# A change to a kernel

A Trainium2 kernel in raw Bass. Each change is traced through the code before it is run; then its result is given, and at the end why.

## The inputs

From the reference program:

~~~python
kernel_name = 'mk_seq_preln_d1_jaxref_r4_b75da5'
~~~

The reference program's inputs, by name, type and shape:

~~~text
L0_attn_x: float32 [4, 2048, 256]
L0_attn_Wq: float32 [256, 256]
L0_attn_bq: float32 [256]
L0_attn_Wk: float32 [256, 256]
L0_attn_bk: float32 [256]
L0_attn_Wv: float32 [256, 256]
L0_attn_bv: float32 [256]
L0_attn_Wo: float32 [256, 256]
L0_attn_bo: float32 [256]
L0_attn_prior_lambda: float32 []
L0_ffn_wqkv: float32 [2, 256, 1536]
L0_ffn_q_scale: float32 [2, 64]
L0_ffn_k_scale: float32 [2, 64]
L0_ffn_wo: float32 [2, 512, 256]
L0_ffn_ln_g: float32 [2, 256]
L0_ffn_ln_b: float32 [2, 256]
L0_ffn_w1: float32 [2, 256, 1364]
L0_ffn_b1: float32 [2, 1364]
L0_ffn_w2: float32 [2, 682, 256]
L0_ffn_b2: float32 [2, 256]
~~~

## The kernel

This version passes the check below. Parts that the changes do not touch are left out, as marked.

~~~python
from contextlib import ExitStack
import numpy as np
import concourse.bass as bass
from concourse import mybir
F32 = mybir.dt.float32
BF16 = mybir.dt.bfloat16
F32R = mybir.dt.float32r
ALU = mybir.AluOpType
ACT = mybir.ActivationFunctionType
X = mybir.AxisListType.X
NB, L, D = 4, 2048, 256
# ... lines 12 to 17 stand in the diff
WIDE0 = 512
QPART = [0, 1, 2, 0, 1, 0]
KPART = [0, 0, 0, 1, 1, 2]
class Queue:
    def __init__(self, eng):
        self.eng, self.seen = eng, {}
    def wait_ge(self, sem, value):
        if self.seen.get(sem, 0) < value:
            self.eng.wait_ge(sem, value)
            self.seen[sem] = value
class Count:
    def __init__(self, sem):
        self.sem, self.n = sem, 0
    def on(self, inst, by=1):
        inst.then_inc(self.sem, by)
        self.n += by
        return self.n
class Phase:
    def __init__(self, nc, tag):
        self.nc, self.tag, self.ctx, self.held = nc, tag, ExitStack(), []
    def sem(self, name):
        self.held.append(self.nc.alloc_semaphore(f"{self.tag}_{name}"))
        return self.held[-1]
# ... lines 41 to 44 left out
    def sems(self, name, n):
        return [self.sem(f"{name}{i}") for i in range(n)]
    def sb(self, name, shape, dt=F32):
        return self.ctx.enter_context(self.nc.sbuf_tensor(f"{self.tag}_{name}", shape, dt))
    def ps(self, name, shape, dt=F32):
        return self.ctx.enter_context(self.nc.psum_tensor(f"{self.tag}_{name}", shape, dt))
def prior():
    i, c = np.arange(32, dtype=np.float32)[:, None], np.arange(WIN, dtype=np.float32)[None, :]
    delta = np.abs(c - np.float32(BAND) - i)
    g = np.zeros_like(delta)
    for p, w, s in ((1.0, 0.8, 0.5), (30.0, 0.4, 2.0)):
        g = g + np.float32(w) * np.exp(-(delta - np.float32(p)) ** 2 / np.float32(2.0 * s * s))
# ... lines 57 to 71 left out
LEAD = W + 3
# ... lines 73 to 124 left out
def attention_tables(units):
# ... lines 126 to 148 left out
    for half in range(2):
# ... lines 150 to 162 left out
    after, todo, later = None, [], []
    for n in range(-LEAD, NS + 1):
        todo, later = later, []
        g1, qb = divmod(n + LEAD, W)
# ... lines 167 to 196 left out
def attention(nc, xs, x1, a):
    ph = Phase(nc, "a")
    sb = ph.sb
# ... lines 200 to 211 left out
    bias = {n: sb("b" + n, [128, 2]) for n in "qk"}
    brow = {n: sb("r" + n, [128, D]) for n in "vo"}
    ident = sb("ident", [128, 128])
    identb = sb("identb", [128, 128], BF16)
# ... lines 216 to 218 left out
    gw = sb("gw", [128, 512 + WIDE0 + 128])
# ... lines 220 to 222 left out
    junk = sb("junk", [128, 512], BF16)
# ... lines 224 to 226 left out
    nh = sb("nh", [128, 4])
# ... lines 228 to 231 left out
    mx = [sb(f"mx{i}", [128, W, 4]) for i in range(2)]
    nm, r1 = sb("nm", [128, W]), sb("r1", [128, W])
    pk = sb("pk", [128, 3, W], BF16)
    row = sb("row", [48, 128], BF16)
    rc = sb("rc", [128, 4, 4])
# ... lines 237 to 239 left out
    banks = [x[:, :] for x in bank] + [wide[i][:, c:c + 512] for i in range(2) for c in (0, 512)]
# ... lines 241 to 243 left out
    where = {c: k for k, c in enumerate(chunks)}
# ... lines 245 to 248 left out
    s_wide, s_exp = ph.sems("wide", 2), ph.sems("exp", 2)
# ... lines 250 to 252 left out
    s_ve, s_rstd, s_norm = ph.sem("ve"), ph.sem("rstd"), ph.sem("normed")
    s_pk, s_x1r, s_xs = ph.sem("pk"), ph.sem("x1_ready"), ph.sem("xs_normed")
    s_dve, s_setup, s_nh, s_ones = ph.sem("dve_step"), ph.sem("setup"), ph.sem("nh"), ph.sem("ones")
# ... lines 256 to 263 left out
    def tensor(eng):
# ... lines 265 to 272 left out
        def turned(what):
            _, b, j, half = what
# ... lines 275 to 286 left out
        def project(what):
            _, b, c, j, n = what
            bk, full = claim(what)
            src = hT_in(what, ("turned", b, j, 1))
# ... lines 291 to 293 left out
        def values(what):
            _, b, j, half = what
            bk, full = claim(what)
            src = hT_in(what, ("turned", b, j, 1))
# ... lines 298 to 311 left out
        def out_project(what):
            _, b, w0 = what
            bk, full = claim(what)
            src = hT_in(what, ("out_T", b, w0))
# ... lines 316 to 321 left out
        def pass1(n, c):
            g, qb = divmod(n + LEAD, W)
            if g < NB * HA:
# ... lines 325 to 327 left out
                eng.matmul(bk, qp[s][0:96, qb * 128:qb * 128 + 128], kp[s][0:96, c * 512:c * 512 + 512], start=True, stop=True).then_inc(full, 1)
        def pass2(n, u):
# ... lines 330 to 334 left out
            if n:
                pe.wait_ge(s_exp[u], n)
# ... lines 337 to 359 left out
        def pv(n):
# ... lines 361 to 366 left out
            for u in halves_of(n):
                pe.wait_ge(s_exp[u], n + 1)
# ... lines 369 to 374 left out
        def rows_T(what):
# ... lines 376 to 378 left out
            eng.transpose(bk.bitcast(BF16)[0:48, 0:128], pk[:, :, :].rearrange("p a b -> p (a b)"), identb[:, :]).then_inc(full, 1)
# ... lines 380 to 389 left out
        pe.wait_ge(s_nh, 2)
# ... lines 391 to 409 left out
    def scalar(eng):
# ... lines 411 to 415 left out
        def turned(what):
            half = what[3]
# ... lines 418 to 422 left out
        def out_T(what):
# ... lines 424 to 427 left out
            eng.activation(hT[ver[what] % 2][:, :, o:o + 256], banks[i].rearrange("p (c n) -> p c n", c=2), ACT.Copy).then_inc(s_free[i], 1)
        def project(what):
# ... lines 430 to 436 left out
            eng.activation(tmp[(m - 1) % 2][:, :], banks[i], ACT.Identity, bias=bias[n][:, c:c + 1]).then_inc(s_whole, 1)
            eng.activation(stage[(m - 1) % 2][:, 0, :], banks[i], ACT.Identity, bias=bias[n][:, c:c + 1]).then_inc(s_free[i], 1)
        def pass2(n, u):
            if 0 <= n < NS:
# ... lines 441 to 443 left out
                eng.activation(pr[(2 * n + u) % NP][:, :], wide[u][:, :], ACT.Exp, scale=0.25).then_inc(s_exp[u], 1)
# ... lines 445 to 464 left out
    def vector(eng):
# ... lines 466 to 468 left out
        def stats(what):
            _, b, j = what
            src = xc_of((b, "v", j))
# ... lines 472 to 478 left out
            eng.tensor_scalar(ve[:, :], mv[:, 4 * j:4 * j + 4, 1], EPS, None, ALU.add).then_inc(s_ve, 1)
        def normal(what):
            _, b, j, half = what
# ... lines 482 to 487 left out
            t.then_inc(s_norm, 1)
        def values(what):
            _, b, j, half = what
# ... lines 491 to 494 left out
            for w in range(2):
                t = eng.tensor_tensor(v[b % 2][:, 4 * j + 2 * half + w, :, 0:DA], banks[i][:, w * D:w * D + D].rearrange("p (h d) -> p h d", d=DA),
                                      brow["v"][:, :].rearrange("p (h d) -> p h d", d=DA), ALU.add)
            t.then_inc(s_free[i], 1)
        def out_project(what):
# ... lines 500 to 506 left out
            eng.tensor_tensor(x2, banks[i].rearrange("p (w d) -> p w d", d=D), x2, ALU.add).then_inc(s_free[i], 1)
            dve.wait_ge(s_free[i], k)
            eng.tensor_tensor(x2, x2, brow["o"][:, :].unsqueeze(1).to_broadcast([128, 2, D]), ALU.add).then_inc(s_x1r, 1)
# ... lines 510 to 517 left out
            eng.tensor_scalar(ve[:, 0:2], mv2[:, i0:i0 + 2, 1], EPS, None, ALU.add).then_inc(s_ve, 1)
        def second(what):
# ... lines 520 to 522 left out
            for w in range(2):
                t = eng.tensor_scalar(xs[:, b * W + w0 + w, :], xc_of(chunk(what))[:, i0 + w, :], mv2[:, i0 + w, 0:1], rs2[:, i0 + w:i0 + w + 1],
                                      ALU.subtract, ALU.mult)
            t.then_inc(s_xs, 1)
        def pass1(n, c):
            g, qb = divmod(n + LEAD, W)
            if g >= NB * HA:
                return
            i, k = slot["p1", g, qb, c]
            dve.wait_ge(s_full[i], k)
            o = 512 * c - 128 * qb
            if -512 - BAND < o < 128 + BAND:
# ... lines 535 to 541 stand in the diff
            if (qb, c) == (W - 1, 3):
                dve.wait_ge(s_free[i], k)
                dve.wait_ge(s_dve, step.on(eng.tensor_reduce(nm[:, :], mx[g % 2][:, :, :], X, ALU.max, negate=True)))
                if g:
                    i, k = slot["rows", g - 1]
                    dve.wait_ge(s_full[i], k)
                dve.wait_ge(s_dve, step.on(eng.tensor_copy(pk[:, 0, :], nm[:, :])))
                dve.wait_ge(s_dve, step.on(eng.tensor_tensor(r1[:, :], nm[:, :], pk[:, 0, :], ALU.subtract)))
                dve.wait_ge(s_dve, step.on(eng.tensor_copy(pk[:, 1, :], r1[:, :])))
                eng.tensor_tensor(pk[:, 2, :], r1[:, :], pk[:, 1, :], ALU.subtract).then_inc(s_pk, 1)
        def rows_T(what):
# ... lines 553 to 557 left out
            eng.tensor_copy(row[:, :], banks[i].bitcast(BF16)[0:48, 0:128]).then_inc(s_free[i], 1)
        def finish_T(what):
# ... lines 560 to 562 left out
            z = banks[i].rearrange("p (s j e) -> p s j e", s=4, j=4)
# ... lines 564 to 567 left out
            t = step.on(eng.reciprocal(rc[:, :, :], z[:, :, :, DA]))
# ... lines 569 to 572 left out
            eng.tensor_tensor(at[:, :, h * DA:h * DA + DA].rearrange("p (j s) d -> p s j d", s=4), z[:, :, :, 0:DA],
                              rc[:, :, :].unsqueeze(3).to_broadcast([128, 4, 4, DA]), ALU.mult).then_inc(s_free[i], 1)
# ... lines 575 to 579 left out
        for half in range(2):
            normal(("turned", 0, 0, half))
        dve.wait_ge(s_const, CONST)
        for j in range(4):
# ... lines 584 to 587 left out
            if j == 1:
                eng.tensor_copy(identb[:, :], ident[:, :])
                eng.tensor_copy(sel[:, :], self32[:, :]).then_inc(s_setup, 1)
                dve.wait_ge(s_dve, step.on(eng.tensor_scalar(lam4[:, :], lam[:, :], 4.0, None, ALU.mult)))
                eng.tensor_scalar(gw[:, :], gw[:, :], lam4[:, :], None, ALU.mult).then_inc(s_setup, 1)
                dve.wait_ge(s_dve, step.on(eng.tensor_scalar(gt[:, :], gt[:, :], lam4[0:96, :], None, ALU.mult)))
# ... lines 594 to 605 left out
        after = norm = None
# ... lines 607 to 636 left out
    def gpsimd(eng):
        pool = Queue(eng)
        n_ve = [0]
        def rstd(dst, n):
            n_ve[0] += 1
            pool.wait_ge(s_ve, n_ve[0])
            eng.tensor_tensor(dst, ve[:, 0:n], nh[:, 0:n], ALU.pow).then_inc(s_rstd, 1)
# ... lines 644 to 656 left out
        eng.memset(nh[:, :], -0.5).then_inc(s_nh, 1)
        for i in range(2):
            t = eng.memset(v[i][:, :, :, DA:DA + 1], 1.0)
        t.then_inc(s_nh, 1)
        pool.wait_ge(s_nh, 1)
# ... lines 662 to 668 left out
        after = None
# ... lines 670 to 684 left out
    def sync(eng):
        sp = Queue(eng)
# ... lines 687 to 691 left out
        def turned(what):
            _, b, j, half = what
            if half == 1:
                i, k = slot[what]
                if where[b, "v", j] + 2 < len(chunks):
                    sp.wait_ge(s_full[i], k)
                load(where[b, "v", j] + 2)
        def project(what):
            _, b, c, j, n = what
            m = count["proj"][what]
            sp.wait_ge(s_lo, m)
            eng.dma_start(parts[n][b, c, :, :, j * 512:j * 512 + 512].rearrange("t p n -> p t n"), stage[(m - 1) % 2][:, :, :]).then_inc(s_part[(m - 1) % 2], 16)
        def pack(g):
# ... lines 705 to 707 left out
            sp.wait_ge(s_part[0], 16 * ((m + 1) // 2))
            sp.wait_ge(s_part[1], 16 * (m // 2))
            if g > 2:
                sp.wait_ge(s_wide[1], (g - 2) * W)
            for n, dst, order in (("q", qp[s], QPART), ("k", kp[s], KPART)):
                for j, p in enumerate(order):
                    eng.dma_start(dst[16 * j:16 * j + 16, :], parts[n][b, h // 8, p, r0:r0 + 16, :]).then_inc(s_pack[s], 16)
        def rows_T(what):
# ... lines 716 to 718 left out
            sp.wait_ge(s_free[i], k)
            if g > 2:
                sp.wait_ge(s_wide[1], (g - 2) * W)
            for p in range(3):
                eng.dma_start(qp[s][96 + p:97 + p, :], row[16 * p:16 * p + 16, :]).then_inc(s_row[s], 16)
        def store(what):
            _, b, w0 = what
            n_xs[0] += 1
            if w0 % 4 == 2:
                k = where[b, "o", w0 // 4]
                sp.wait_ge(s_x1r, n_xs[0])
                eng.dma_start(x1[b, (w0 - 2) * 128:(w0 + 2) * 128, :].rearrange("(w p) d -> p w d", p=128), xc[k % 2][:, :, :]).then_inc(s_x1[k % 2], 16)
        def second(what):
            _, b, w0 = what
            if w0 % 4 == 2:
                k = where[b, "o", w0 // 4]
                n_st = sum(1 for c in chunks[:k + 1] if c[1] == "o" and where[c] % 2 == k % 2)
                if k + 2 < len(chunks):
                    sp.wait_ge(s_x1[k % 2], 16 * n_st)
                    sp.wait_ge(s_xs, b * 8 + w0 // 2 + 1)
# ... lines 739 to 743 left out
        for n in "qk":
            eng.dma_start(bias[n][:, :], a["b" + n]).then_inc(s_const, 16)
# ... lines 746 to 750 left out
        eng.dma_start(gw[:, :], a["wide"]).then_inc(s_const, 16)
        eng.dma_start(ident[:, :], a["ident"]).then_inc(s_const, 16)
# ... lines 753 to 759 left out
        after = norm = None
# ... lines 761 to 785 left out
        for s in range(2):
            sp.wait_ge(s_x1[s], 16 * sum(1 for c in chunks if c[1] == "o" and where[c] % 2 == s))
    with nc.Block() as block:
        block.tensor(tensor)
        block.scalar(scalar)
        block.vector(vector)
        block.gpsimd(gpsimd)
# ... lines 793 to 799 stand in the diff
def rotary():
    half = np.arange(0, DL, 2, dtype=np.float32)
    inv = np.float32(1.0) / np.float32(10000.0) ** (half / np.float32(DL))
    t = np.arange(L, dtype=np.float32)
    f = t[:, None] * inv[None, :]
    f = np.concatenate([f, f], 1)
    base = (half + np.float32(0.4 * DL)) / np.float32(1.4 * DL)
    power = (t - np.float32(L // 2)) / np.float32(64.0)
    s = base[None, :] ** power[:, None]
# ... lines 809 to 820 stand in the diff
    t = 4 * g
    up = xs[:, t:t + 4, 128:256]
    for p, n in ROUNDS:
        eng.dma_start(dst[p + 1:p + 1 + n, :, :], up[p:p + n, :, :]).then_inc(sem, 16)
    o = int(t % W == 0)
    eng.dma_start(dst[0:1, o:4, :], xs[127:128, t - 1 + o:t + 3, 128:256]).then_inc(sem, 16)
def local_layer(nc, xs, layer, a):
    ph = Phase(nc, f"l{layer}")
    sb = ph.sb
    wq = [sb(f"wqkv{i}", [128, 2, 3 * HL * DL], F32R) for i in range(2)]
# ... lines 831 to 838 stand in the diff
    qk = sb("qk", [128, 2, HL, DL])
# ... lines 840 to 846 stand in the diff
    v = [sb(f"v{i}", [128, HL * DL]) for i in range(5)]
    p = [sb(f"p{i}", [128, HL, 2, 128]) for i in range(2)]
# ... lines 849 to 854 stand in the diff
    R = [ph.ps(f"R{i}", [128, 512]) for i in range(2)]
    O = ph.ps("O", [128, 512])
    stage = [x[:, :, :, :].rearrange("p a h d -> p a (h d)") for x in (t1[0], t2)]
# ... lines 858 to 866 stand in the diff
    s_qs, s_ks = ph.sems("q_stacked", 2), ph.sems("k_stacked", 3)
    s_max, s_exp, s_rc, s_norm, s_half = (ph.sem(n) for n in ("max", "exp", "recip", "normed", "out_half"))
    s_pc, s_oh, s_ol, s_res = (ph.sem(n) for n in ("pT_copied", "o_hi", "o_lo", "res"))
    s_prod, s_sqr, s_ss, s_inv, s_rot, s_ready, s_table = (ph.sem(n) for n in ("products", "sq_summed", "ss", "inverse", "rotated", "ready", "table"))
    n_zero = sum(1 for g in range(NT // 4) if 4 * g % W == 0)
    def place(t, k):
        return 1 - k if t % W and t % 3 == 0 else k
    def pos(t, pair):
        return 4 * t + pair + 1
    def zero_rows(g):
        return sum(1 for k in range(g + 1) if 4 * k % W == 0)
    def tensor(eng):
        pe = Queue(eng)
        def x_T(t):
            g = t // 4
            src = [xs[:, t, 0:128], sh[g % 2][:, t % 4, :]]
            pe.wait_ge(s_ident, 16)
            pe.wait_ge(s_z, zero_rows(g))
            pe.wait_ge(s_sh[g % 2], SHIFT * (g // 2 + 1))
            if t:
                pe.wait_ge(s_v, t)
            for c in range(2):
                m = eng.transpose(G[0][:, c * 128:c * 128 + 128], src[c], ident[:, :])
            m.then_inc(s_xT, 1)
        def qkv(t, n):
# ... lines 892 to 900 left out
            for x, z in PASSES:
                for c in range(2):
                    m = eng.matmul(G[n % 2][:, :], hT[x][:, c * 128:c * 128 + 128], wq[z][:, c, n * 512:n * 512 + 512], start=i == 0, stop=i == 5)
# ... lines 904 to 910 stand in the diff
                pe.wait_ge(s_kl, t)
            for i in range(4):
                m = eng.transpose(T[:, i * 128:i * 128 + 128], t1[t % 2][:, n, 2 * i:2 * i + 2, :].rearrange("p h d -> p (h d)"), ident[:, :])
            m.then_inc(s_qkT, 1)
# ... lines 915 to 926 stand in the diff
            step = slots[-1] - slots[0] or 1
            for x in (kh, kl):
# ... lines 929 to 935 stand in the diff
            pe.wait_ge(s_norm, pos(t, pair))
            if pos(t, pair) > 2:
                pe.wait_ge(s_pc, pos(t, pair) - 2)
            for h in range(2):
                for k in ([0, 1] if t % W else [1]):
                    m = eng.transpose(r[:, (2 * k + h) * 128:(2 * k + h) * 128 + 128], p[t % 2][:, 2 * pair + h, place(t, k), :], ident[:, :])
            m.then_inc(s_pT, 1)
        def pv(t, pair):
            w = t % W
            pe.wait_ge(s_pc, pos(t, pair))
# ... lines 946 to 948 left out
            for k in ([0, 1] if w else [1]):
                for h in range(2):
                    hh = 2 * pair + h
                    m = eng.matmul(O[64 * h:64 * h + 64, pair * 128:pair * 128 + 128], v[(t - 1 + k) % 5][:, hh * DL:hh * DL + DL], pT[pair][:, k, h, :],
                                   start=k == 0 or w == 0, stop=k == 1, skip_group_check=True)
            m.then_inc(s_pv, 1)
        def out(t):
# ... lines 956 to 960 left out
            for c in range(4):
                eng.matmul(G[1][:, :], oT[0][:, c * 128:c * 128 + 128], wo[:, c, :, :].rearrange("p z n -> p (z n)"),
                           start=c == 0, stop=True, skip_group_check=True)
            for c in range(4):
                m = eng.matmul(G[1][:, 0:D], oT[1][:, c * 128:c * 128 + 128], wo[:, c, 0, :], start=False, stop=True, skip_group_check=True)
            m.then_inc(s_out, 1)
        def on(f, t, *args):
            if 0 <= t < NT:
                f(t, *args)
# ... lines 970 to 988 left out
    def scalar(eng):
# ... lines 990 to 1006 left out
        def squares(t):
            act.wait_ge(s_qk, 2 * t + 2)
            act.wait_ge(s_mask, 1)
# ... lines 1010 to 1021 left out
        def sim(t, pair):
            w, s = t % W, S[pair % 2]
            z = s[:, :].rearrange("p (h k n) -> p h k n", h=2, k=2)
            act.wait_ge(s_max, pos(t, pair))
            if t > 1:
                act.wait_ge(s_pT, 4 * (t - 2) + pair + 1)
            for h in range(2):
# ... lines 1029 to 1035 stand in the diff
            act.wait_ge(s_pT, pos(t, pair))
            if t:
                act.wait_ge(s_pv, pos(t - 1, pair))
            eng.activation(pT[pair][:, :, :, :].rearrange("p k h n -> p (k h n)")[:, lo:512], R[pair % 2][:, lo:512], ACT.Copy).then_inc(s_pc, 1)
# ... lines 1040 to 1044 left out
        def on(f, t, *args):
            if 0 <= t < NT:
                f(t, *args)
# ... lines 1048 to 1071 left out
    def vector(eng):
        dve = Queue(eng)
        def x_lo(t):
            h = hT
            dve.wait_ge(s_xh, t + 1)
            eng.tensor_tensor(h[1][:, :], G[0][:, 0:256], h[0][:, :].bitcast(F32), ALU.subtract).then_inc(s_xl, 1)
# ... lines 1078 to 1084 stand in the diff
                dve.wait_ge(s_qkT, 2 * (t - 2) + 2)
            eng.tensor_tensor(t1[s][:, :, :, :], qk[:, :, :, :], tb[:, :, 0, :].unsqueeze(2).to_broadcast([128, 2, HL, DL]), ALU.mult)
        def rotate_half(t, i):
            tb = tab[t % 3]
            if t:
                dve.wait_ge(s_rot, t)
            m = eng.tensor_tensor(t2[:, :, :, 32 * i:32 * i + 32], qk[:, :, :, 32 - 32 * i:64 - 32 * i],
                                  tb[:, :, 1, 32 * i:32 * i + 32].unsqueeze(2).to_broadcast([128, 2, HL, 32]), ALU.mult)
            if i:
                m.then_inc(s_prod, 1)
        def lengths(t):
            s = t % 2
            dve.wait_ge(s_sq, t + 1)
            eng.tensor_reduce(ss[s][:, :], sq[:, :, :, :].rearrange("p a h d -> p (a h) d"), X, ALU.add).then_inc(s_sqr, 1)
# ... lines 1099 to 1109 stand in the diff
            if t:
                if n:
                    dve.wait_ge(s_ks[(t - 1) % 3], 96 * ((t - 1) // 3 + 1))
                else:
                    dve.wait_ge(s_qs[(t - 1) % 2], 64 * ((t - 1) // 2 + 1))
            eng.tensor_tensor(d[1][:, :, :].rearrange("p a n -> p (a n)"), T[:, :], d[0][:, :, :].rearrange("p a n -> p (a n)").bitcast(F32),
                              ALU.subtract).then_inc(lo, 1)
        def sim(t, pair):
# ... lines 1118 to 1131 stand in the diff
            eng.tensor_tensor(o[1][:, :], O[:, :], o[0][:, :].bitcast(F32), ALU.subtract).then_inc(s_ol, 1)
        def out(t):
            dve.wait_ge(s_out, t + 1)
            dve.wait_ge(s_sh[t // 4 % 2], SHIFT * (t // 8 + 1))
            if (t + 1) % W:
                g = (t + 1) // 4
                dve.wait_ge(s_sh[g % 2], SHIFT * (g // 2 + 1))
            eng.tensor_tensor(xs[:, t, :], G[1][:, 0:D], xs[:, t, :], ALU.add).then_inc(s_half, 1)
            dve.wait_ge(s_half, t + 1)
            eng.tensor_tensor(xs[:, t, :], G[1][:, D:2 * D], xs[:, t, :], ALU.add).then_inc(s_res, 1)
# ... lines 1142 to 1153 stand in the diff
        m.then_inc(s_kT0, 1)
        for n in range(NT + 4):
            if n == 0:
# ... lines 1157 to 1168 stand in the diff
            on(rotate_half, n, 0)
            on(sim, n - 2, 0)
            on(rotate_half, n, 1)
# ... lines 1172 to 1184 stand in the diff
            if g < NT // 4 and 4 * g % W == 0:
                if g > 1:
                    pool.wait_ge(s_xT, 4 * (g - 2) + 4)
                eng.memset(sh[g % 2][0:1, 0, :], 0.0).then_inc(s_z, 1)
        def scale_table(t):
            pool.wait_ge(s_tab[t % 3], 16 * (t // 3 + 1))
            pool.wait_ge(s_cw, 48)
            eng.tensor_tensor(tab[t % 3][:, :, :, :], tab[t % 3][:, :, :, :], qsc[:, :, :, :], ALU.mult).then_inc(s_table, 1)
        def lengths(t):
            s = t % 2
# ... lines 1195 to 1206 stand in the diff
                f(t, *args)
        zero_row(0)
        eng.memset(nh[:, :], -0.5).then_inc(s_nh, 1)
        pool.wait_ge(s_nh, 1)
        scale_table(0)
        for n in range(NT + 4):
            if n % 4 == 0:
# ... lines 1214 to 1220 stand in the diff
        def load_wqkv(n):
            eng.dma_start(stage[n % 2], a["wqkv"][layer, :, n * 512:n * 512 + 512].rearrange("(c p) n -> p c n", p=128)).then_inc(s_cq[n % 2], 16)
# ... lines 1223 to 1229 stand in the diff
                sp.wait_ge(s_sim, 4 * (t - 2) + 4)
            for h in range(2):
                rows = slice(64 * h, 64 * h + 64)
                if n:
                    s = t % 3
                    for r in range(2):
                        eng.dma_start(kh[64 * r:64 * r + 64, h, s, :, :].bitcast(F32), kT[0][rows, :, :].bitcast(F32)).then_inc(s_ks[s], 16)
# ... lines 1237 to 1240 left out
        eng.dma_start(ident[:, :], a["ident"]).then_inc(s_ident, 16)
        shift_in(eng, xs, sh[0], s_sh[0], 0)
# ... lines 1243 to 1245 left out
        load_table(1)
        eng.dma_start(qsc[:, :, :, :].rearrange("p a b d -> p (a b d)"), a["qsc"][layer].partition_broadcast(128)).then_inc(s_cw, 16)
        eng.dma_start(mask32, a["causal"]).then_inc(s_cw, 16)
# ... lines 1249 to 1254 stand in the diff
                if g > 1:
                    sp.wait_ge(s_xT, 4 * (g - 2) + 4)
                shift_in(eng, xs, sh[g % 2], s_sh[g % 2], g)
# ... lines 1258 to 1263 stand in the diff
        block.tensor(tensor)
        block.scalar(scalar)
        block.vector(vector)
# ... lines 1267 to 1269 left out
def feed_forward(nc, xs, layer, last, x1, y, s_y, a):
    ph = Phase(nc, f"f{layer}")
    sb = ph.sb
# ... lines 1273 to 1278 left out
    ident = sb("ident", [128, 128])
    nh = sb("nh", [128, 4])
    sh = [sb(f"sh{i}", [128, 4, 128]) for i in range(3)]
# ... lines 1282 to 1293 left out
    s_sh, s_z, s_x = ph.sems("sh", 3), ph.sem("zero_row"), ph.sems("x", 2)
    s_ident, s_c1, s_cw, s_nh = ph.sem("ident"), ph.sem("c1"), ph.sem("cw"), ph.sem("nh")
    s_w1h, s_w1l, s_w2h, s_w2l = ph.sem("w1_hi"), ph.sem("w1_lo"), ph.sem("w2_hi"), ph.sem("w2_lo")
    s_bias, s_b1 = ph.sem("bias"), ph.sem("b1")
    s_st, s_ve, s_rs, s_norm, s_T, s_hh, s_hl = (ph.sem(n) for n in ("stats", "var", "rstd", "normed", "turned", "h_hi", "h_lo"))
    s_gate, s_val, s_gelu, s_uf, s_uh, s_ul = (ph.sem(n) for n in ("gate", "value", "gelu", "uf", "u_hi", "u_lo"))
    s_Y, s_add, s_res, s_all = (ph.sem(n) for n in ("Y", "Y_added", "res", "res_all"))
# ... lines 1301 to 1304 left out
    def tensor(eng):
        pe = Queue(eng)
        def turned(g, i):
            pe.wait_ge(s_ident, 16)
            pe.wait_ge(s_norm, 4 * g + i + 1)
# ... lines 1310 to 1357 left out
    def scalar(eng):
# ... lines 1359 to 1365 left out
        def hidden(g, j):
# ... lines 1367 to 1372 left out
            eng.activation(gg[j % 2][:, :], F[2 * (j % 2) + 1][0:FW, :], ACT.Gelu, bias=b1[:, FC + j:FC + j + 1]).then_inc(s_gelu, 1)
# ... lines 1374 to 1379 left out
        for c in range(2):
            eng.activation(w1[0][:, c, :], r1[:, c, :], ACT.Copy, scale=lg[:, c:c + 1]).then_inc(s_w1h, 1)
# ... lines 1382 to 1390 left out
    def vector(eng):
        dve = Queue(eng)
        def statistics(g, i):
# ... lines 1394 to 1397 left out
            dve.wait_ge(s_sh[g % 3], SHIFT * (g // 3 + 1))
            dve.wait_ge(s_z, zero_rows(g))
            eng.bn_stats(st[:, 1, :], sh[g % 3][:, i, :]).then_inc(s_st, 1)
            dve.wait_ge(s_st, 2 * t + 1)
            eng.bn_aggr(mv[s][:, i, :], st[:, :, :].rearrange("p a b -> p (a b)")).then_inc(s_st, 1)
            if i == 3:
                dve.wait_ge(s_st, 2 * t + 2)
                eng.tensor_scalar(ve[s][:, :, 0], mv[s][:, :, 1], EPS, None, ALU.add).then_inc(s_ve, 1)
        def normal(g, i):
# ... lines 1407 to 1412 left out
            n.then_inc(s_norm, 1)
# ... lines 1414 to 1417 left out
        def hidden(g, j):
# ... lines 1419 to 1422 left out
            eng.scalar_tensor_tensor(uf[j % 2][:, :], F[2 * (j % 2)][0:FW, :], b1[:, j:j + 1], gg[j % 2][:, :], ALU.add, ALU.mult).then_inc(s_uf, 1)
            dve.wait_ge(s_uh, k + 1)
            eng.tensor_tensor(d[1][:, :], uf[j % 2][:, :], d[0][:, :].bitcast(F32), ALU.subtract).then_inc(s_ul, 1)
        def out(g, i):
            t = 4 * g + i
            dve.wait_ge(s_Y, t + 1)
            dve.wait_ge(s_sh[g % 3], SHIFT * (g // 3 + 1))
            if (t + 1) % W:
                n = (t + 1) // 4
                dve.wait_ge(s_sh[n % 3], SHIFT * (n // 3 + 1))
            eng.tensor_tensor(xs[:, t, :], Y[i % 2][:, 0:D], xs[:, t, :], ALU.add).then_inc(s_add, 1)
            dve.wait_ge(s_add, t + 1)
            dve.wait_ge(s_cw, 32)
            eng.tensor_tensor(xs[:, t, :], xs[:, t, :], b2[:, :], ALU.add).then_inc(s_res, 1)
# ... lines 1437 to 1442 left out
        for c in range(2):
            dve.wait_ge(s_w1h, c + 1)
            eng.scalar_tensor_tensor(w1[1][:, c, :], r1[:, c, :], lg[:, c:c + 1], w1[0][:, c, :].bitcast(F32), ALU.mult, ALU.subtract).then_inc(s_w1l, 1)
        dve.wait_ge(s_bias, 1)
        eng.tensor_tensor(b1[:, :], F[3][0:FW, 0:2 * FC], b1[:, :], ALU.add).then_inc(s_b1, 1)
# ... lines 1448 to 1465 left out
    def gpsimd(eng):
        pool = Queue(eng)
        def zero_row(g):
            if g < NG and 4 * g % W == 0:
                if g > 2:
                    pool.wait_ge(s_norm, 4 * (g - 3) + 4)
                eng.memset(sh[g % 3][0:1, 0, :], 0.0).then_inc(s_z, 1)
        def rstd(g):
            s = g % 2
            pool.wait_ge(s_ve, g + 1)
            eng.tensor_tensor(rs[s][:, :, 0], ve[s][:, :, 0], nh[:, :], ALU.pow).then_inc(s_rs, 1)
# ... lines 1477 to 1492 left out
    def sync(eng):
        sp = Queue(eng)
# ... lines 1495 to 1529 left out
def program(nc, a, y):
    x1 = nc.dram_tensor("x1", [NB, L, D], F32, kind="Internal").ap()
    with nc.sbuf_tensor("xs", [128, NT, D], F32) as xs, nc.semaphore("stored") as s_y:
        attention(nc, xs, x1, a)
        for layer in range(2):
# ... lines 1535 to 1562 left out
~~~

## The check

Each version is built for the chip and then run in the instruction-level simulator with its race detector on. The run must end, and the outputs must be finite and agree with the reference within bounds. A version can fail by a data race, a semaphore race, a deadlock, NaN or inf, wrong values, a read of memory that it has not written, or a refusal by the build. The simulator fills memory that was never written with NaN and refuses most reads of bytes that still belong to an earlier tile. The race detector takes semaphore waits and drains, with what follows from them, as order. Queue order serves between TensorE's matmuls and transposes, except in the row-tile case below; on another engine it does not order a compute instruction's write after an earlier compute instruction's read, whatever the distance. It also counts as data races, when nothing orders them, two engines on one PSUM bank and 32-partition quadrant, reads included; two matmuls from different row tiles of one tiling mode into one bank and quadrant; and two Pool instructions in which different Q7 cores both read or both write the same 16 partitions, the cores being counted from each operand's start partition. A wait on an engine's compute instruction covers its earlier compute instructions. Most reads of SBUF or PSUM bytes last written under another tensor's name are refused, padding included.

## Change 1, to the kernel above

~~~diff
--- before.py
+++ after.py
@@ -12,6 +12,7 @@
 W = L // 128
 NT = NB * W
 EPS = 1e-5
+LOWEST = -3.4028234663852886e38
 HA, DA = 16, 16
 BAND = 59
 WIN = 32 + 2 * BAND
@@ -535,7 +536,7 @@
                 if junk_of:
                     dve.wait_ge(*junk_of.pop())
                 junk_of.append((s_free[i], k))
-                t = eng.tensor_tensor_reduce(junk[:, :], banks[i], gw[:, o + WIDE0:o + WIDE0 + 512], 1.0, 0.0, ALU.add, ALU.max, mx[g % 2][:, qb, c:c + 1])
+                t = eng.tensor_tensor_reduce(junk[:, :], banks[i], gw[:, o + WIDE0:o + WIDE0 + 512], 1.0, LOWEST, ALU.add, ALU.max, mx[g % 2][:, qb, c:c + 1])
             else:
                 t = eng.tensor_reduce(mx[g % 2][:, qb, c:c + 1], banks[i], X, ALU.max)
             t.then_inc(s_free[i], 1)
@@ -793,7 +794,7 @@
         block.sync(sync)
     ph.close()
 HL, DL = 8, 64
-NEG = -3.3895313892515355e38
+FAR = 3.3895313892515355e38
 FC, FW = 6, 114
 ROUNDS = [(0, 112), (112, 15)]
 PASSES = ((0, 0), (0, 1), (1, 0))
@@ -809,12 +810,12 @@
     s = np.concatenate([s, s], 1)
     sign = np.concatenate([-np.ones(32), np.ones(32)]).astype(np.float32)
     cos, sin = np.cos(f), np.sin(f) * sign
-    e = np.float32(8.0)
+    e = np.float32(-8.0)
     q, k = np.stack([cos * s * e, sin * s * e], 1), np.stack([cos / s, sin / s], 1)
     return np.ascontiguousarray(np.stack([q, k], 1).astype(np.float32).reshape(W, 128, 2, 2, DL).transpose(1, 0, 2, 3, 4))
 def causal():
     r, c = np.arange(128)[:, None], np.arange(128)[None, :]
-    m = np.concatenate([np.where(c >= r, 0.0, NEG), np.where(c <= r, 0.0, NEG)], 1)
+    m = np.concatenate([np.where(c >= r, 0.0, FAR), np.where(c <= r, 0.0, FAR)], 1)
     return np.concatenate([m, m], 1).astype(np.float32)
 SHIFT = 16 * 3
 def shift_in(eng, xs, dst, sem, g):
@@ -831,8 +832,8 @@
     wo = sb("wo", [128, 4, 2, D], F32R)
     tab = [sb(f"tab{i}", [128, 2, 2, DL]) for i in range(3)]
     qsc = sb("qsc", [128, 2, 2, DL])
-    ident, identb = sb("ident", [128, 128]), sb("identb", [128, 128], BF16)
-    mask = [sb(f"mask{i}", [128, 2, 2, 128], BF16) for i in range(2)]
+    ident = sb("ident", [128, 128])
+    mask = [sb(f"mask{i}", [128, 256], BF16) for i in range(2)]
     nh = sb("nh", [128, 16])
     sh = [sb(f"sh{i}", [128, 4, 128]) for i in range(2)]
     hT = [sb(f"hT{k}", [128, 256], F32R) for k in range(2)]
@@ -840,7 +841,7 @@
     sq = sb("sq", [128, 2, HL, DL])
     t1 = [sb(f"t1{i}", [128, 2, HL, DL]) for i in range(2)]
     t2 = sb("t2", [128, 2, HL, DL])
-    ss, ri = [sb(f"ss{i}", [128, 16]) for i in range(2)], [sb(f"ri{i}", [128, 16]) for i in range(2)]
+    ss, ri = [sb(f"ss{i}", [128, 16]) for i in range(2)], [sb(f"ri{i}", [128, 16]) for i in range(3)]
     qT, kT = [sb(f"qT{k}", [128, 4, 128], F32R) for k in range(2)], [sb(f"kT{k}", [128, 4, 128], F32R) for k in range(2)]
     qs = [sb(f"qs{i}", [128, 2, 4, 128], F32R) for i in range(2)]
     kh, kl = (sb(n, [128, 2, 3, 4, 128], F32R) for n in ("kh", "kl"))
@@ -849,6 +850,7 @@
     nm, sm, rc = ([sb(f"{n}{i}", [128, HL]) for i in range(2)] for n in ("nm", "sm", "rc"))
     pT = [sb(f"pT{i}", [128, 2, 2, 128]) for i in range(4)]
     oT = [sb(f"oT{k}", [128, 512], F32R) for k in range(2)]
+    scaled = nc.dram_tensor(f"scaled{layer}", [W, 128, 2, 2, DL], F32, kind="Internal").ap()
     G = [ph.ps(f"G{i}", [128, 512]) for i in range(2)]
     T = ph.ps("T", [128, 512])
     S = [ph.ps(f"S{i}", [128, 512]) for i in range(2)]
@@ -858,9 +860,9 @@
     mask32, wraw = sq[:, 0, :, :].rearrange("p h d -> p (h d)"), t1[1][:, :, :, :].rearrange("p a h d -> p (a h d)")
     wraw_c = wraw.rearrange("p (c n) -> p c n", n=D)
     s_ident, s_cq, s_cw = ph.sem("ident"), ph.sems("cq", 2), ph.sem("cw")
-    s_sh, s_z, s_tab = ph.sems("sh", 2), ph.sem("zero_row"), ph.sems("tab", 3)
+    s_sh, s_z, s_tab, s_kept = ph.sems("sh", 2), ph.sem("zero_row"), ph.sems("tab", 3), ph.sems("table_kept", 3)
     s_wqh, s_wql, s_woh, s_wol = ph.sem("wq_hi"), ph.sem("wq_lo"), ph.sem("wo_hi"), ph.sem("wo_lo")
-    s_mask, s_kT0, s_idb, s_nh = ph.sem("mask"), ph.sem("kT_zero"), ph.sem("identb"), ph.sem("nh")
+    s_mask, s_kT0, s_nh = ph.sem("mask"), ph.sem("kT_zero"), ph.sem("nh")
     s_xT, s_qkv, s_qkT, s_sim, s_pT, s_pv, s_out = (ph.sem(n) for n in ("xT", "qkv", "qkT", "sim", "pT", "pv", "out"))
     s_xh, s_xl, s_qk, s_v, s_sq = (ph.sem(n) for n in ("x_hi", "x_lo", "qk", "v", "squares"))
     s_qh, s_ql, s_kh, s_kl = (ph.sem(n) for n in ("q_hi", "q_lo", "k_hi", "k_lo"))
@@ -904,7 +906,7 @@
                     i += 1
             m.then_inc(s_qkv, 1)
         def qk_T(t, n):
-            pe.wait_ge(s_ready, t + 1)
+            pe.wait_ge(s_ready if n else s_rot, t + 1)
             if n:
                 pe.wait_ge(s_ql, t + 1)
             elif t:
@@ -915,12 +917,9 @@
         def sim(t, pair):
             w, s = t % W, S[pair % 2]
             z = s[:, :].rearrange("p (h k n) -> p h k n", h=2, k=2)
-            pe.wait_ge(s_idb, 1)
             pe.wait_ge(s_kT0, 1)
-            pe.wait_ge(s_mask, 1)
             if pos(t, pair) > 2:
                 pe.wait_ge(s_exp, pos(t, pair) - 2)
-            eng.matmul(s[:, :], identb[:, :], mask[place(t, 0)][:, :, :, :].rearrange("p h k n -> p (h k n)"), start=True, stop=False, skip_group_check=True)
             pe.wait_ge(s_qs[t % 2], 64 * (t // 2 + 1))
             pe.wait_ge(s_ks[t % 3], 96 * (t // 3 + 1))
             slots = [t % 3] if not w else [0, 2] if t % 3 == 0 else [t % 3 - 1, t % 3]
@@ -929,7 +928,7 @@
                 for h in range(2):
                     m = eng.matmul(z[:, h, 0:2, :] if w else z[:, h, 1, :], qs[t % 2][:, h, pair, :],
                                    x[:, h, slots[0]:slots[-1] + 1:step, pair, :] if w else x[:, h, slots[0], pair, :],
-                                   start=False, stop=True, skip_group_check=True)
+                                   start=x is kh and h == 0, stop=True, skip_group_check=True)
             m.then_inc(s_sim, 1)
         def p_T(t, pair):
             r = R[pair % 2]
@@ -1029,7 +1028,7 @@
                 hh = 2 * pair + h
                 dst = p[t % 2][:, hh, :, :].rearrange("p k n -> p (k n)") if w else p[t % 2][:, hh, 1, :]
                 src = s[:, h * 256:h * 256 + 256] if w else z[:, h, 1, :]
-                y = eng.activation(dst, src, ACT.Exp, bias=nm[t % 2][:, hh:hh + 1], accum_out=sm[t % 2][:, hh:hh + 1])
+                y = eng.activation(dst, src, ACT.Exp, scale=-1.0, bias=nm[t % 2][:, hh:hh + 1], accum_out=sm[t % 2][:, hh:hh + 1])
             y.then_inc(s_exp, 1)
         def p_T(t, pair):
             lo = 0 if t % W else 256
@@ -1078,7 +1077,10 @@
         def rotate(t):
             s, tb = t % 2, tab[t % 3]
             dve.wait_ge(s_qk, 2 * t + 2)
-            dve.wait_ge(s_table, t + 1)
+            if t < W:
+                dve.wait_ge(s_table, t + 1)
+            else:
+                dve.wait_ge(s_tab[t % 3], 16 * (t // 3 + 1))
             dve.wait_ge(s_wql, 3)
             dve.wait_ge(s_wol, 1)
             if t > 1:
@@ -1099,11 +1101,10 @@
             dve.wait_ge(s_sqr, t + 1)
             eng.tensor_scalar(ss[s][:, :], ss[s][:, :], 1e-24, None, ALU.max).then_inc(s_ss, 1)
         def scale(t):
-            s = t % 2
-            flat = t1[s][:, :, :, :].rearrange("p a h d -> p (a h) d")
+            k = t1[t % 2][:, 1, :, :]
             dve.wait_ge(s_rot, t + 1)
             dve.wait_ge(s_inv, t + 1)
-            eng.tensor_tensor(flat, flat, ri[s][:, :].unsqueeze(2).to_broadcast([128, 16, DL]), ALU.mult).then_inc(s_ready, 1)
+            eng.tensor_tensor(k, k, ri[t % 3][:, HL:2 * HL].unsqueeze(2).to_broadcast([128, HL, DL]), ALU.mult).then_inc(s_ready, 1)
         def qk_lo(t, n):
             d, hi, lo = (kT, s_kh, s_kl) if n else (qT, s_qh, s_ql)
             dve.wait_ge(hi, t + 1)
@@ -1118,14 +1119,19 @@
             w, s = t % W, S[pair % 2]
             z = s[:, :].rearrange("p (h k n) -> p h k n", h=2, k=2)
             dve.wait_ge(s_sim, pos(t, pair))
-            eng.tensor_reduce(nm[t % 2][:, 2 * pair:2 * pair + 2], s[:, :].rearrange("p (h k) -> p h k", h=2) if w else z[:, :, 1, :],
-                              X, ALU.max, negate=True).then_inc(s_max, 1)
-        def recip(t, pair):
-            o = 2 * pair
-            dve.wait_ge(s_exp, pos(t, pair))
+            dve.wait_ge(s_inv, t + 1)
+            for h in range(2):
+                hh = 2 * pair + h
+                y = s[:, h * 256:h * 256 + 256] if w else z[:, h, 1, :]
+                m = eng.tensor_tensor_reduce(y, y, mask[place(t, 0)][:, :] if w else mask[0][:, 128:256], ri[t % 3][:, hh:hh + 1], -LOWEST,
+                                             ALU.add, ALU.min, nm[t % 2][:, hh:hh + 1])
+            m.then_inc(s_max, 1)
+        def recip(t, half):
+            o = 4 * half
+            dve.wait_ge(s_exp, pos(t, 2 * half + 1))
             if t > 1:
-                dve.wait_ge(s_norm, pos(t - 2, pair))
-            eng.reciprocal(rc[t % 2][:, o:o + 2], sm[t % 2][:, o:o + 2]).then_inc(s_rc, 1)
+                dve.wait_ge(s_norm, pos(t - 2, 2 * half + 1))
+            eng.reciprocal(rc[t % 2][:, o:o + 4], sm[t % 2][:, o:o + 4]).then_inc(s_rc, 1)
         def o_lo(t):
             o = oT
             dve.wait_ge(s_oh, t + 1)
@@ -1142,12 +1148,11 @@
         def on(f, t, *args):
             if 0 <= t < NT:
                 f(t, *args)
-        dve.wait_ge(s_ident, 16)
-        eng.tensor_copy(identb[:, :], ident[:, :]).then_inc(s_idb, 1)
         x_lo(0)
         for n in range(3):
             dve.wait_ge(s_wqh, n + 1)
             eng.tensor_tensor(wq[1][:, :, n * 512:n * 512 + 512], stage[n % 2], wq[0][:, :, n * 512:n * 512 + 512].bitcast(F32), ALU.subtract).then_inc(s_wql, 1)
+        dve.wait_ge(s_ident, 16)
         for h in range(2):
             m = eng.tensor_scalar(kl[64:128, h, :, :, :].rearrange("p s a n -> p (s a) n"),
                                   ident[64:128, :].unsqueeze(1).to_broadcast([64, 12, 128]), 0.0, None, ALU.mult)
@@ -1157,12 +1162,12 @@
                 dve.wait_ge(s_cw, 48)
                 for i in range(2):
                     for k in range(2):
-                        m = eng.tensor_copy(mask[i][:, :, k, :], mask32.rearrange("p (h k n) -> p h k n", h=2, k=2)[:, :, k ^ i, :])
+                        m = eng.tensor_copy(mask[i][:, 128 * k:128 * k + 128], mask32[:, 128 * (k ^ i):128 * (k ^ i) + 128])
                 m.then_inc(s_mask, 1)
                 dve.wait_ge(s_woh, 1)
                 eng.tensor_tensor(wo[:, :, 1, :], wraw_c, wo[:, :, 0, :].bitcast(F32), ALU.subtract).then_inc(s_wol, 1)
             on(scale, n - 1)
-            on(recip, n - 3, 3)
+            on(recip, n - 3, 1)
             on(o_lo, n - 4)
             on(rotate, n)
             on(qk_lo, n - 1, 0)
@@ -1172,13 +1177,11 @@
             on(qk_lo, n - 1, 1)
             on(sim, n - 2, 1)
             on(lengths, n)
-            on(recip, n - 2, 0)
             on(sim, n - 2, 2)
             on(out, n - 4)
-            on(recip, n - 2, 1)
+            on(recip, n - 2, 0)
             on(x_lo, n + 1)
             on(sim, n - 2, 3)
-            on(recip, n - 2, 2)
     def gpsimd(eng):
         pool = Queue(eng)
         def zero_row(g):
@@ -1195,12 +1198,15 @@
             pool.wait_ge(s_prod, t + 1)
             eng.tensor_tensor(t1[s][:, :, :, :], t1[s][:, :, :, :], t2[:, :, :, :], ALU.add).then_inc(s_rot, 1)
             pool.wait_ge(s_ss, t + 1)
-            eng.tensor_tensor(ri[s][:, :], ss[s][:, :], nh[:, :], ALU.pow).then_inc(s_inv, 1)
+            if t > 2:
+                pool.wait_ge(s_max, pos(t - 3, 3))
+                pool.wait_ge(s_ready, t - 2)
+            eng.tensor_tensor(ri[t % 3][:, :], ss[s][:, :], nh[:, :], ALU.pow).then_inc(s_inv, 1)
         def normalise(t, pair):
             w, o = t % W, 2 * pair
             z = p[t % 2][:, o:o + 2, :, :]
             z = z.rearrange("p h k n -> p h (k n)") if w else z[:, :, 1, :]
-            pool.wait_ge(s_rc, pos(t, pair))
+            pool.wait_ge(s_rc, 2 * t + pair // 2 + 1)
             eng.tensor_tensor(z, z, rc[t % 2][:, o:o + 2].unsqueeze(2).to_broadcast([128, 2, 256 if w else 128]), ALU.mult).then_inc(s_norm, 1)
         def on(f, t, *args):
             if 0 <= t < NT:
@@ -1214,7 +1220,8 @@
                 zero_row((n + 4) // 4)
             for pair in range(4):
                 on(normalise, n - 3, pair)
-            on(scale_table, n + 1)
+            if n + 1 < W:
+                scale_table(n + 1)
             on(lengths, n)
     def sync(eng):
         sp = Queue(eng)
@@ -1223,7 +1230,12 @@
         def load_table(t):
             if t > 2:
                 sp.wait_ge(s_prod, t - 2)
-            eng.dma_start(tab[t % 3][:, :, :, :], a["rotary"][:, t % W, :, :, :]).then_inc(s_tab[t % 3], 16)
+            for k in range(max(t - 3, 0), t - 2) if t < W else range(W - 3, W):
+                sp.wait_ge(s_kept[k % 3], 16 * (k // 3 + 1))
+            eng.dma_start(tab[t % 3][:, :, :, :], a["rotary"][:, t, :, :, :] if t < W else scaled[t % W, :, :, :, :]).then_inc(s_tab[t % 3], 16)
+        def keep_table(t):
+            sp.wait_ge(s_table, t + 1)
+            eng.dma_start(scaled[t, :, :, :, :], tab[t % 3][:, :, :, :]).then_inc(s_kept[t % 3], 16)
         def stack(t, n):
             sp.wait_ge(s_kl if n else s_ql, t + 1)
             if t > 1:
@@ -1249,6 +1261,7 @@
         eng.dma_start(wraw.rearrange("p (c n) -> p c n", n=D), a["lwo"][layer].rearrange("(c p) n -> p c n", p=128)).then_inc(s_cw, 16)
         sp.wait_ge(s_wql, 1)
         load_wqkv(2)
+        keep_table(0)
         for n in range(NT + 1):
             g = (n + 4) // 4
             if n % 4 == 0 and g < NT // 4:
@@ -1258,6 +1271,8 @@
             if n:
                 stack(n - 1, 0)
                 stack(n - 1, 1)
+            if n + 1 < W:
+                keep_table(n + 1)
             if n + 2 < NT:
                 load_table(n + 2)
     with nc.Block() as block:
~~~

### Trace

1. The hunks in order.
   - `LOWEST` is a new constant. It becomes the reduction start in attention `pass1`.
   - `NEG` becomes `FAR` (positive), and the q factor `e` becomes -8.
   - `identb` goes, `mask` shrinks to [128, 256] BF16, `ri` gets three buffers, and a DRAM tensor `scaled` appears. `s_kept` (3) is added and `s_idb` removed.
   - PE `qk_T(t, 0)` waits on `s_rot`. PE `sim` loses the mask matmul and two waits, and `start` moves to the first kh matmul.
   - ACT Exp takes `scale=-1.0`.
   - DVE `rotate` waits on `s_tab` from t = 16. `scale` covers only k. `sim` is an in-place PSUM `tensor_tensor_reduce`. `recip` runs per half, and mask building changes.
   - Pool writes `ri[t % 3]`, waits on `s_rc` per half, and scales tables only for t < 16.
   - SP gains `keep_table`, and `load_table` reads `scaled` for t >= 16.

2. Attention `pass1`. The start of a max changes from 0.0 to the lowest fp32 number, exact in fp32. `mx` then holds the true chunk maximum, like the `tensor_reduce` branch. A softmax shift by the true maximum stays correct.

3. Signs. q is negated by `e`, so S holds -q·k. The mask adds +3.3895e38, which is the largest bf16, so the cast keeps it finite. Min over (S + mask) times a positive `ri` gives -max(sim) in `nm`. Exp computes exp(-z + nm) = exp(sim - max). A masked entry gives 0.

   Does FAR overflow? FAR + S stays below 3.4028e38 for ordinary scores. The product with `ri` grows only when a q row's length is below about 1, which 64 projected elements of a unit-scale row make unlikely. On the chip even an infinity would go to exp(-inf) = 0, which the Trainium skill's ScalarE page gives as exp's special result. Small residue.

4. Scaling. `ss` is laid out (a h), so q heads are columns 0..7 and k heads 8..15. S rows are q positions, since `qs` is stationary, so `ri[t % 3][:, hh:hh + 1]` is the proper per-partition factor with hh = 2*pair + h. `scale` takes `HL:2 * HL`, shape [128, 8] broadcast to [128, 8, 64], matching `t1[t % 2][:, 1, :, :]`. Each length is applied once.

5. Operands of the new reduce. S is the only PSUM tensor input. The mask, `ri` and `nm` are SBUF at partition 0, and the PSUM output is fp32. This meets the one-PSUM-input and 4-byte write rules of the Trainium skill's PSUM page. The printed lines show the scale place taking 1.0; a [P, 1] operand there is in the general form the skill gives for Vector scalars. Whether this builder takes it is not shown.

6. Mask layout. For t = 1, `place` = 0: mask[0] = previous then causal, slots [0, 1]. For t = 3, slots [0, 2]: slot 0 is the current block, and mask[1] starts with `mask32[:, 128:256]`, causal. For t = 16, w = 0: `z[:, h, 1, :]` with mask[0] half 1, causal. All match.

7. PSUM flags. kh h = 0 has start and clears the bank's bits. kh h = 1 has no start and finds clear bits, so it overwrites. Both kl matmuls find set bits and add. At w = 0 only halves 1 are written and read. PE order holds among the four.

8. Does DVE read `mask` with no wait on `s_mask`? ACT `squares(0)` waits `s_mask` 1, and `lengths(0)` on DVE waits `s_sq` 1 in trip 0. `sim(0, 0)` runs in trip 2. That chain orders the write before the read. The ACT squares that overwrite `mask32` also follow `s_mask`.

9. S bank handoffs. DVE starts after `s_sim`; ACT waits `s_max`, incremented on the second of two reduces; PE waits `s_exp` at pos - 2. No two engines overlap. `nm[t % 2]` is rewritten in trip t + 2, after `recip(t - 2, 1)` in trip t + 1 waited for `s_exp` pos(t - 2, 3).

10. PE `qk_T(t, 0)` after `s_rot` t + 1: Pool's add finished t1, and DVE `scale` writes only the k half, so PE's read is disjoint. Bank T is protected by `s_kl` t. `rotate(t + 2)` waits `s_qkT` 2t + 2; k's transpose itself waited `s_ready`, so both readers and the scale write are behind it.

11. `ri[t % 3]`. Pool at t = 3 waits `s_max` pos(0, 3) = 4 and `s_ready` 1 before overwriting slot 0. Both are met by DVE trip 2, while Pool is in trip 3. At t = 63 it waits pos(60, 3) = 244, met in DVE trip 62. No cycle. Readers use `s_inv` t + 1.

12. `recip`. Half 0 waits `s_exp` pos(t, 1) in trip t + 2, after `sim` pair 2; half 1 waits pos(t, 3) in trip t + 3. `s_rc` counts 2t + 1 and 2t + 2; `normalise` asks 2t + pair // 2 + 1, giving 1, 1, 2, 2 at t = 0. For rc reuse, `s_norm` pos(t - 2, 1) or pos(t - 2, 3) covers both pairs read. ACT's rewrite of `sm` follows `s_pT` of t - 2, hence `s_norm`, hence `s_rc` of the half. At the last, `recip(63, 1)` runs at n = 66, inside range(68).

13. Tables. keep(k) waits `s_table` k + 1. load(3) waits kept k = 0, so `s_kept[0]` 16; load(15) waits k = 12, `s_kept[0]` 80. load(16) waits k = 13, 14, 15: `s_kept[1]` 80, `s_kept[2]` 80, `s_kept[0]` 96. Keeps per slot number 6, 5, 5, so these are final totals and every row of `scaled` is written. Two keeps on one semaphore are separated by the load between them, so the values are exact. Slot 16 % 3 = 1 also waits `s_prod` 14.

14. Deadlock at n = 14: SP does stack(13), keep(15), load(16). keep(15) needs Pool trip 14's `scale_table(15)`, after `normalise(11, 3)`, which needs `recip(11, 1)` early in DVE trip 14. `scale(13)` before it needs only Pool trip 13. Table 15 was loaded at SP n = 13. Nothing needs later SP work. At n = 0, keep(1) needs Pool trip 0, whose `scale_table(1)` uses table 1, loaded before the loop. For t >= 16, `rotate` waits `s_tab[t % 3]` at 16 * (t // 3 + 1): t = 16 gives 96, the sixth load in slot 1 (1, 4, 7, 10, 13, 16). Shapes [128, 2, 2, 64] agree.

15. Removed `identb`: the printed transposes use `ident`, and the moved `s_ident` wait still precedes kl's zeroing. SBUF shrinks on balance, and the semaphore growth is two.

16. Weighing: no fault is found. The riskiest new access is the in-place PSUM reduce with a pointer scale, closed for ordering by `s_sim`, `s_inv` and `s_max`. The residue is how the builder treats the pointer scale and the size of FAR times `ri`. The forecast is a pass.

Verdict before the run: it passes the check (chance of passing: 82 in 100).

### Result

The version passed the check. It also gave the right result on a Trainium2 chip.

## Why change 1 passed

A near version failed with a semaphore race:

~~~text
SemaphoreRace: SP (I-57753) waits for semaphore $111 l0_tables_kept >= 16, which can be met by SP (I-57735) (incremented it to 16) and also by SP (I-57750) (incremented it to 32): on hardware the wait may pass after either.
~~~

From that version to this one (the hunks that bear on the fault; 12 others are left out):

~~~diff
--- before.py
+++ after.py
@@ -861,5 +861,5 @@
     wraw_c = wraw.rearrange("p (c n) -> p c n", n=D)
     s_ident, s_cq, s_cw = ph.sem("ident"), ph.sems("cq", 2), ph.sem("cw")
-    s_sh, s_z, s_tab, s_kept = ph.sems("sh", 2), ph.sem("zero_row"), ph.sems("tab", 3), ph.sem("tables_kept")
+    s_sh, s_z, s_tab, s_kept = ph.sems("sh", 2), ph.sem("zero_row"), ph.sems("tab", 3), ph.sems("table_kept", 3)
     s_wqh, s_wql, s_woh, s_wol = ph.sem("wq_hi"), ph.sem("wq_lo"), ph.sem("wo_hi"), ph.sem("wo_lo")
     s_mask, s_kT0, s_nh = ph.sem("mask"), ph.sem("kT_zero"), ph.sem("nh")
@@ -1230,11 +1231,10 @@
             if t > 2:
                 sp.wait_ge(s_prod, t - 2)
-                sp.wait_ge(s_kept, 16 * min(t - 2, W))
-            if t == W:
-                sp.wait_ge(s_kept, 16 * W)
+            for k in range(max(t - 3, 0), t - 2) if t < W else range(W - 3, W):
+                sp.wait_ge(s_kept[k % 3], 16 * (k // 3 + 1))
             eng.dma_start(tab[t % 3][:, :, :, :], a["rotary"][:, t, :, :, :] if t < W else scaled[t % W, :, :, :, :]).then_inc(s_tab[t % 3], 16)
         def keep_table(t):
             sp.wait_ge(s_table, t + 1)
-            eng.dma_start(scaled[t, :, :, :, :], tab[t % 3][:, :, :, :]).then_inc(s_kept, 16)
+            eng.dma_start(scaled[t, :, :, :, :], tab[t % 3][:, :, :, :]).then_inc(s_kept[t % 3], 16)
         def stack(t, n):
             sp.wait_ge(s_kl if n else s_ql, t + 1)
~~~

The likeliest break was the new `scaled` path. `keep_table` sends DMAs that `load_table` waits to see finished before it overwrites a table slot or reads `scaled`.

In the near version every keep incremented one semaphore. `load_table(3)` waited `s_kept` >= 16 with keep 0 and keep 1 both issued. The message names that wait, met by either of two SP increments, to 16 and to 32. The pair is likely keeps 0 and 1.

The Trainium skill's DMA page gives the chip side: up to 16 engines finish independently, so two DMAs in flight on one semaphore can fill each other's count. It asks for one semaphore per in-flight slot.

Here `s_kept[k % 3]` does that. `load_table(3)` waits only for k = 0, `s_kept[0]` >= 16. Keep 3, the next on that semaphore, waits through `s_table` for a scaled table 3, and load 3 was issued behind that wait. Before `scaled` is first read, `range(W - 3, W)` waits k = 13, 14, 15: 80 on [1], 80 on [2], 96 on [0]. These are the full totals of 5, 5 and 6 keeps.

For the changed arithmetic, `dve.wait_ge(s_inv, t + 1)` covers the `ri` factor, and Pool's waits on `s_max` and `s_ready` protect its three slots.

The trace in hindsight. Step 13 decided it: "Two keeps on one semaphore are separated by the load between them" is the property that the near version lacked, and its 80, 80 and 96 recount correctly. Step 5 left open whether the builder takes a [P, 1] operand as the reduce scale; the build and the chip's right result settle that. Step 3 rested on a guess about q row lengths for FAR times `ri`; the result settles it for the tested inputs only. Steps 11, 12 and 14 recount correctly: 244, trip 66 inside `range(68)`, and a `scale_table(15)` that needs no later SP work.

To carry over. When a change adds DMAs whose completion guards buffer reuse, list for each wait which increments that it does not count can be in flight at that moment without being ordered after the ones it counts; with any such on the same semaphore the count does not tell which DMA has finished, so check for one semaphore per in-flight slot and final totals before the first read back.
